# A change to a kernel

A Trainium2 kernel in raw Bass. Each change is traced through the code before it is run; then its result is given, and at the end why.

## The inputs

From the reference program:

~~~python
kernel_name = 'mk_adj_resnorm_d2_adj_r2_86e014'
~~~

The reference program's inputs, by name, type and shape:

~~~text
x: float32 [16, 512, 256]
adj: int32 [16, 512, 512]
L0_gnn_attn_w: float32 [3, 512]
L0_gnn_attn_b: float32 [3]
L0_gnn_W1: float32 [3, 256, 1024]
L0_gnn_b1: float32 [3, 1024]
L0_gnn_W2: float32 [3, 1024, 256]
L0_gnn_b2: float32 [3, 256]
L0_gnn_g1: float32 [3, 256]
L0_gnn_beta1: float32 [3, 256]
L0_gnn_g2: float32 [3, 256]
L0_gnn_beta2: float32 [3, 256]
L1_gnn_W: float32 [256, 256]
L1_gnn_a: float32 [512, 1]
~~~

## The kernel

This version passes the check below.

~~~python
import concourse.bass as bass
from concourse import mybir
from contextlib import ExitStack
B, N, D, F = 16, 512, 256, 1024
FFN_LAYERS = 3
LAST = FFN_LAYERS
LAYERS = FFN_LAYERS + 1
P = 128
NT = N // P
DT = D // P
FT = F // P
EPS = 1e-5
SLOPE = 0.2
MASKED = 9e15
TOP = 16
STREAMS = LAYERS
ORDER = (2, 1, 0, 3)
ROUNDS = B + LAYERS - 1
SLOTS = ROUNDS * LAYERS
HIDDEN = 3
BODY = STREAMS * LAYERS
FIRST_STEP = -3
LOOP_FIRST = (LAYERS - 1) * LAYERS + 1
LOOP_COUNT = (SLOTS - LAYERS * (LAYERS - 1) - 3 - LOOP_FIRST) // BODY
def slot(j):
    if not 0 <= j < SLOTS:
        return None
    layer = ORDER[j % LAYERS]
    b = j // LAYERS - layer
    return (layer, b) if 0 <= b < B else None
def is_ffn(j):
    return slot(j) is not None and slot(j)[0] < FFN_LAYERS
def is_last(j):
    return slot(j) is not None and slot(j)[0] == LAST
def is_skip(j):
    return slot(j) is not None and slot(j)[0] == FFN_LAYERS - 1
def is_first(j):
    return slot(j) is not None and slot(j)[0] == 0
def is_any(j):
    return slot(j) is not None
def before(kind, j):
    return sum(1 for m in range(max(0, min(j, SLOTS))) if kind(m))
def hidden(k, f):
    return (FT * before(is_ffn, k) + f) % HIDDEN
def scores_at(k):
    return (4, 5) if is_last(k + 1) else (6, 7)
class Step:
    def __init__(self, k, turn=None):
        self.k, self.turn = k, turn
    def count(self, kind, j, per, extra=0):
        c = per * before(kind, j) + extra
        if self.turn is None:
            return c
        return self.turn * (per * (before(kind, LOOP_FIRST + BODY) - before(kind, LOOP_FIRST))) + c
    def batch(self, j):
        b = slot(j)[1]
        return b if self.turn is None else self.turn * STREAMS + b
def run_steps(engine, step):
    for k in range(FIRST_STEP, LOOP_FIRST):
        step(Step(k))
    with engine.Fori(0, LOOP_COUNT) as turn:
        for k in range(LOOP_FIRST, LOOP_FIRST + BODY):
            step(Step(k, turn))
    for k in range(LOOP_FIRST + LOOP_COUNT * BODY, SLOTS + 1):
        step(Step(k))
def gnn_kernel(nc, x, adj, attn_w, attn_b, W1, b1, W2, b2, g1, beta1, g2, beta2, W, a, out):
    f32, f32r, bf16, i32 = (mybir.dt.float32, mybir.dt.float32r, mybir.dt.bfloat16, mybir.dt.int32)
    ALU = mybir.AluOpType
    ACT = mybir.ActivationFunctionType
    x_v = x.rearrange("b (t p) d -> b p t d", p=P)
    out_v = out.rearrange("b (t p) d -> b p t d", p=P)
    adj_v = adj.rearrange("b (t p) j -> b p t j", p=P)
    ctx = ExitStack()
    with ctx:
        def sb(name, shape, dt=f32):
            return ctx.enter_context(nc.sbuf_tensor(name, shape, dt))
        def bank(name):
            return ctx.enter_context(nc.psum_tensor(name, [P, 512], f32))
        def sem(name):
            return ctx.enter_context(nc.semaphore(name))
        w1h = sb("w1h", [P, FFN_LAYERS, DT, F], f32r)
        w1l = sb("w1l", [P, FFN_LAYERS, DT, F], f32r)
        w2h = sb("w2h", [P, FFN_LAYERS, FT, D], f32r)
        w2l = sb("w2l", [P, FFN_LAYERS, FT, D], f32r)
        wg = sb("wg", [P, DT, D])
        attn_b_w = sb("attn_b_w", [P, FFN_LAYERS, 2, D])
        a_b = sb("a_b", [P, 2, D])
        b2_b = sb("b2_b", [P, FFN_LAYERS, D])
        g1_b = sb("g1_b", [P, FFN_LAYERS, D])
        beta1_b = sb("beta1_b", [P, FFN_LAYERS, D])
        g2_b = sb("g2_b", [P, FFN_LAYERS, D])
        beta2_b = sb("beta2_b", [P, FFN_LAYERS, D])
        attn_bias = sb("attn_bias", [P, FFN_LAYERS])
        b1_col = sb("b1_col", [P, FFN_LAYERS * FT])
        ident = sb("ident", [P, P])
        minus_half = sb("minus_half", [P, NT])
        waited = sb("waited", [P, NT])
        feat = [sb(f"feat{q}", [P, NT, D]) for q in range(STREAMS)]
        mask = [sb(f"mask{q}", [P, NT, N], bf16) for q in range(STREAMS)]
        wh = sb("wh", [P, NT, D])
        prob = [sb(f"prob{i}", [P, NT, N]) for i in range(2)]
        small = sb("small", [P, N])
        hid = [sb(f"hid{i}", [P, NT, D]) for i in range(2)]
        hTh = sb("hTh", [P, DT, N], f32r)
        hTl = sb("hTl", [P, DT, N], f32r)
        gf = sb("gf", [P, 2, N])
        gh = sb("gh", [P, HIDDEN, N], f32r)
        gl = sb("gl", [P, 2, N], f32r)
        dot = sb("dot", [P, 2, 2, NT])
        source = sb("source", [P, 2, NT])
        carrier = sb("carrier", [P, NT])
        low = sb("low", [P, 2, NT])
        den = sb("den", [P, 2, NT])
        rden = sb("rden", [P, NT])
        top = sb("top", [P, 2, TOP])
        stats = {n: sb(f"stats_{n}", [P, NT, 6]) for n in ("att", "fin", "ffn", "skip")}
        mom = {n: sb(f"mom_{n}", [P, NT, 2]) for n in ("att", "fin", "ffn", "skip")}
        veps = {n: sb(f"veps_{n}", [P, NT]) for n in ("att", "fin", "ffn", "skip")}
        rstd = {n: sb(f"rstd_{n}", [P, NT]) for n in ("att", "fin", "ffn", "skip")}
        tb = [bank(f"tb{i}") for i in range(2)]
        fb = [bank(f"fb{i}") for i in range(2)]
        yb = [bank(f"yb{i}") for i in range(2)]
        ab = [bank(f"ab{i}") for i in range(2)]
        sj = tb[0]
        consts_loaded = sem("consts_loaded")
        ident_ready = sem("ident_ready")
        weights_in = [sem(f"weights_in{i}") for i in range(2)]
        weights_hi = sem("weights_hi")
        weights_lo = sem("weights_lo")
        x_loaded = sem("x_loaded")
        adj_loaded = sem("adj_loaded")
        diag_loaded = sem("diag_loaded")
        skip_added = sem("skip_added")
        stored = sem("stored")
        hT_out = sem("hT_out")
        pT_out = sem("pT_out")
        agg_out = sem("agg_out")
        sj_out = sem("sj_out")
        up_out = sem("up_out")
        down_out = sem("down_out")
        xT_out = sem("xT_out")
        wh_out = sem("wh_out")
        hTh_done = sem("hTh_done")
        pT_copied = sem("pT_copied")
        small_done = sem("small_done")
        relu_done = sem("relu_done")
        exp_done = sem("exp_done")
        gelu_done = sem("gelu_done")
        xT_copied = sem("xT_copied")
        wh_copied = sem("wh_copied")
        elu_exp = sem("elu_exp")
        hTl_done = sem("hTl_done")
        gl_done = sem("gl_done")
        dots_done = sem("dots_done")
        masked_done = sem("masked_done")
        cut_done = sem("cut_done")
        elu_in = sem("elu_in")
        ab_read = sem("ab_read")
        att_var = sem("att_var")
        att_norm = sem("att_norm")
        fin_sum = sem("fin_sum")
        fin_var = sem("fin_var")
        fin_norm = sem("fin_norm")
        ffn_sum = sem("ffn_sum")
        ffn_var = sem("ffn_var")
        ffn_norm = sem("ffn_norm")
        skip_var = sem("skip_var")
        skip_norm = sem("skip_norm")
        mask_made = sem("mask_made")
        diag_made = sem("diag_made")
        score_made = sem("score_made")
        plus_b2 = sem("plus_b2")
        att_rstd = sem("att_rstd")
        fin_rstd = sem("fin_rstd")
        ffn_rstd = sem("ffn_rstd")
        skip_rstd = sem("skip_rstd")
        def stream(j):
            return slot(j)[1] % STREAMS
        chunks = []
        for l in range(FFN_LAYERS):
            for d in range(DT):
                chunks.append((W1[l].rearrange("(d p) n -> p d n", p=P)[:, d, :],
                               w1h[:, l, d, :], w1l[:, l, d, :]))
            for h in range(2):
                rows = slice(h * FT // 2, (h + 1) * FT // 2)
                chunks.append((W2[l].rearrange("(f p) n -> p f n", p=P)[:, rows, :],
                               w2h[:, l, rows, :].rearrange("p f n -> p (f n)"),
                               w2l[:, l, rows, :].rearrange("p f n -> p (f n)")))
        def staged(c):
            return hid[c % 2][:, :, :].rearrange("p t d -> p (t d)")
        def load_views():
            yield wg[:, :, :], W.rearrange("(d p) n -> p d n", p=P)
            yield attn_b_w[:, :, :, :].rearrange("p l s d -> p (l s d)"), attn_w.rearrange("l d -> (l d)")
            yield a_b[:, :, :].rearrange("p s d -> p (s d)"), a.rearrange("d o -> (d o)")
            for dst, src in ((b2_b, b2), (g1_b, g1), (beta1_b, beta1), (g2_b, g2), (beta2_b, beta2)):
                yield dst[:, :, :].rearrange("p l d -> p (l d)"), src.rearrange("l d -> (l d)")
            yield attn_bias[:, :], attn_b
        N_CONSTS = 10
        block = ctx.enter_context(nc.Block())
        @block.sync
        def _(sp):
            for n, (dst, src) in enumerate(load_views()):
                if n:
                    src = src.partition_broadcast(P)
                sp.dma_start(dst, src).then_inc(consts_loaded, 16)
            with nc.allow_non_contiguous_dma(reason="one small load of a bias, turned"):
                sp.dma_start(b1_col[:, :], b1.rearrange("l (f p) -> p (l f)", p=P)).then_inc(consts_loaded, 16)
            for c, (src, hi, lo) in enumerate(chunks):
                if c >= 2:
                    sp.wait_ge(weights_lo, c - 1)
                dst = staged(c)
                if len(src.shape) == 3:
                    dst = dst.rearrange("p (f n) -> p f n", n=D)
                sp.dma_start(dst, src).then_inc(weights_in[c % 2], 16)
            def step(s):
                k = s.k
                j = k + 3
                if is_first(j):
                    if is_last(k):
                        sp.wait_ge(fin_sum, s.count(is_last, k + 1, 1))
                    elif before(is_first, j):
                        sp.wait_ge(dots_done, s.count(is_any, j - 3, 1))
                    sp.dma_start(feat[stream(j)][:, :, :], x_v[s.batch(j)]).then_inc(x_loaded, 16)
                if is_last(k - 1):
                    sp.wait_ge(fin_norm, s.count(is_last, k, 1))
                    sp.dma_start(out_v[s.batch(k - 1)], wh[:, :, :]).then_inc(stored, 16)
            run_steps(sp, step)
            sp.wait_ge(stored, 16 * B)
        @block.gpsimd
        def _(pool):
            g = nc.gpsimd
            g.memset(ident[:, :], 0.0).then_inc(ident_ready, 1)
            g.memset(minus_half[:, :], -0.5).then_inc(ident_ready, 1)
            pool.wait_ge(ident_ready, 2)
            g.affine_select(out=ident[:, :], in_=ident[:, :], compare_op=ALU.not_equal, fill=1.0,
                            base=0, pattern=[[-1, P]], channel_multiplier=1).then_inc(ident_ready, 1)
            pool.wait_ge(ident_ready, 3)
            pool.wait_ge(consts_loaded, 16 * N_CONSTS)
            def power(kind):
                return g.tensor_tensor(rstd[kind][:, :], veps[kind][:, :], minus_half[:, :], ALU.pow)
            def may_wait():
                g.tensor_tensor(waited[:, :], minus_half[:, :], minus_half[:, :], ALU.mult)
                pool.drain()
            def load_adjacency(s, j):
                if is_first(j):
                    if before(is_any, j - 2):
                        pool.wait_ge(masked_done, s.count(is_any, j - 2, NT))
                        may_wait()
                    g.dma_start(mask[stream(j)][:, :, :], adj_v[s.batch(j)]).then_inc(adj_loaded, 16)
                if is_last(j):
                    pool.wait_ge(masked_done, s.count(is_any, j - 6, NT))
                    may_wait()
                    for t in range(NT):
                        cols = slice(t * P, (t + 1) * P)
                        g.dma_start(mask[stream(j)][:, t, cols], adj_v[s.batch(j)][:, t, cols])\
                         .then_inc(diag_loaded, 16)
            def masks(s, j, t):
                if is_first(j):
                    if t == 0:
                        pool.wait_ge(adj_loaded, s.count(is_first, j + 1, 16))
                        may_wait()
                    tile = mask[stream(j)][:, t, :]
                    g.tensor_scalar(tile, tile, 0.0, -MASKED, ALU.is_le, ALU.mult)
                    pool.drain()
                    diag = mask[stream(j)][:, t, t * P:(t + 1) * P]
                    g.affine_select(out=diag, in_=diag, compare_op=ALU.not_equal, fill=0.0, base=0,
                                    pattern=[[-1, P]], channel_multiplier=1).then_inc(mask_made, 1)
                if is_last(j):
                    if t == 0:
                        pool.wait_ge(diag_loaded, s.count(is_last, j + 1, 16 * NT))
                        may_wait()
                    diag = mask[stream(j)][:, t, t * P:(t + 1) * P]
                    g.tensor_scalar(diag, diag, 0.0, -MASKED, ALU.is_le, ALU.mult).then_inc(diag_made, 1)
            def score_sum(s, j, t):
                pool.wait_ge(relu_done, s.count(is_any, j, NT, t + 1))
                p = prob[j % 2][:, t, :]
                g.tensor_tensor(p, p, small[:, :], ALU.add).then_inc(score_made, 1)
            def step(s):
                k = s.k
                if is_ffn(k):
                    l = slot(k)[0]
                    pool.wait_ge(hT_out, s.count(is_ffn, k + 1, DT))
                    h = hid[k % 2][:, :, :]
                    bias = b2_b[:, l:l + 1, :].to_broadcast([P, NT, D])
                    g.tensor_tensor(h, h, bias, ALU.add).then_inc(plus_b2, 1)
                if is_last(k - 1):
                    pool.wait_ge(fin_var, s.count(is_last, k, 1))
                    power("fin").then_inc(fin_rstd, 1)
                if is_skip(k - 2):
                    pool.wait_ge(skip_var, s.count(is_skip, k - 1, 1))
                    power("skip").then_inc(skip_rstd, 1)
                if is_ffn(k - 1):
                    pool.wait_ge(ffn_var, s.count(is_ffn, k, 1))
                    power("ffn").then_inc(ffn_rstd, 1)
                load_adjacency(s, k + 4)
                if is_skip(k - 1):
                    pool.wait_ge(ffn_norm, s.count(is_ffn, k, 1))
                    may_wait()
                    g.dma_start(feat[stream(k - 1)][:, :, :], x_v[s.batch(k - 1)], accum_op=ALU.add)\
                     .then_inc(skip_added, 16)
                masks(s, k + 3, 0)
                masks(s, k + 3, 1)
                if is_ffn(k + 1):
                    pool.wait_ge(att_var, s.count(is_ffn, k + 2, 1))
                    power("att").then_inc(att_rstd, 1)
                masks(s, k + 3, 2)
                masks(s, k + 3, 3)
                if is_any(k + 2):
                    for t in range(NT):
                        score_sum(s, k + 2, t)
            run_steps(pool, step)
        @block.scalar
        def _(act):
            ac = nc.scalar
            for c, (src, hi, lo) in enumerate(chunks):
                act.wait_ge(weights_in[c % 2], 16 * (c // 2 + 1))
                ac.activation(hi, staged(c), ACT.Copy).then_inc(weights_hi, 1)
            act.wait_ge(consts_loaded, 16 * N_CONSTS)
            def exponentials(s, j, t):
                act.wait_ge(masked_done, s.count(is_any, j, NT, t + 1))
                p = prob[j % 2][:, t, :]
                ac.activation(p, p, ACT.Exp, bias=low[:, j % 2, t:t + 1], scale=-1.0,
                              accum_out=den[:, j % 2, t:t + 1]).then_inc(exp_done, 1)
            def copy_pT(s, j, t):
                act.wait_ge(pT_out, s.count(is_any, j, NT, t + 1))
                bank = tb[1] if is_last(j) else tb[t % 2]
                ac.activation(prob[j % 2][:, t, :], bank[:, :], ACT.Copy).then_inc(pT_copied, 1)
            def source_scores(s, j, t):
                if t == 0:
                    act.wait_ge(sj_out, s.count(is_any, j + 1, 1))
                    if before(is_any, j):
                        act.wait_ge(score_made, s.count(is_any, j, NT))
                    ac.activation(small[:, :], sj[:, :], ACT.Copy, scale=SLOPE).then_inc(small_done, 1)
                    act.wait_ge(small_done, s.count(is_any, j + 1, 1))
                ac.activation(prob[j % 2][:, t, :], small[:, :], ACT.Relu, bias=source[:, j % 2, t:t + 1],
                              scale=(1.0 - SLOPE) / SLOPE).then_inc(relu_done, 1)
            def step(s):
                k = s.k
                for f in range(FT):
                    if is_ffn(k):
                        l = slot(k)[0]
                        act.wait_ge(up_out, s.count(is_ffn, k, FT, f + 1))
                        if f >= HIDDEN or before(is_ffn, k):
                            act.wait_ge(down_out, s.count(is_ffn, k, FT, f + 1 - HIDDEN))
                        if f >= 2 or before(is_ffn, k):
                            act.wait_ge(gl_done, s.count(is_ffn, k, FT, f - 1))
                        b, i = b1_col[:, l * FT + f:l * FT + f + 1], hidden(k, f)
                        ac.activation(gh[:, i, :], fb[f % 2][:, :], ACT.Gelu, bias=b)
                        ac.activation(gf[:, f % 2, :], fb[f % 2][:, :], ACT.Gelu, bias=b).then_inc(gelu_done, 1)
                    if is_any(k + 1) and f == 1 and not is_last(k):
                        for t in range(NT):
                            exponentials(s, k + 1, t)
                    if is_ffn(k + 1):
                        if f == 1:
                            copy_pT(s, k + 1, 0)
                            copy_pT(s, k + 1, 1)
                        if f in (2, 3):
                            copy_pT(s, k + 1, f)
                        if f == 6:
                            for d in range(DT):
                                act.wait_ge(hT_out, s.count(is_ffn, k + 1, DT, d + 1))
                                ac.activation(hTh[:, d, :], tb[d][:, :], ACT.Copy).then_inc(hTh_done, 1)
                    if is_last(k) and f == 1:
                        act.wait_ge(elu_in, s.count(is_last, k + 1, 1))
                        ac.activation(wh[:, :, :], wh[:, :, :], ACT.Exp).then_inc(elu_exp, 1)
                    if is_last(k + 1) and f >= 6:
                        copy_pT(s, k + 1, f - 6)
                    if is_any(k + 2) and f in scores_at(k):
                        n = f - scores_at(k)[0]
                        source_scores(s, k + 2, 2 * n)
                        source_scores(s, k + 2, 2 * n + 1)
                if is_last(k + 1):
                    if is_any(k + 2):
                        for t in range(NT):
                            exponentials(s, k + 2, t)
                    copy_pT(s, k + 1, 2)
                    copy_pT(s, k + 1, 3)
                j = k + 3
                if is_last(j):
                    for d in range(DT):
                        act.wait_ge(xT_out, s.count(is_last, j, DT, d + 1))
                        ac.activation(prob[j % 2][:, d, :], tb[d][:, :], ACT.Copy).then_inc(xT_copied, 1)
                    if before(is_last, j):
                        act.wait_ge(stored, s.count(is_last, j, 16))
                    for h in range(2):
                        act.wait_ge(wh_out, s.count(is_last, j, 2, h + 1))
                        rows = wh[:, 2 * h:2 * h + 2, :].rearrange("p t d -> p (t d)")
                        ac.activation(rows, ab[h][:, :], ACT.Copy).then_inc(wh_copied, 1)
            run_steps(act, step)
        @block.vector
        def _(dve):
            v = nc.vector
            for c, (src, hi, lo) in enumerate(chunks):
                dve.wait_ge(weights_hi, c + 1)
                v.tensor_tensor(lo, staged(c), hi.bitcast(f32), ALU.subtract).then_inc(weights_lo, 1)
            dve.wait_ge(consts_loaded, 16 * N_CONSTS)
            def moments(kind, rows, done):
                dve.drain()
                for t in range(NT):
                    v.bn_aggr(mom[kind][:, t, :], stats[kind][:, t, :])
                dve.drain()
                v.tensor_scalar(veps[kind][:, :], mom[kind][:, :, 1], EPS, None, ALU.add).then_inc(done, 1)
            def variance(kind, rows, done):
                dve.drain()
                for t in range(NT):
                    v.bn_stats(stats[kind][:, t, :], rows[:, t, :])
                moments(kind, rows, done)
            def centre(kind, rows, gamma):
                for t in range(NT):
                    v.scalar_tensor_tensor(out=rows[:, t, :], in0=rows[:, t, :], scalar=mom[kind][:, t, 0:1],
                                           in1=gamma, op0=ALU.subtract, op1=ALU.mult)
                dve.drain()
            def scale(kind, rows, dst, beta, done):
                for t in range(NT):
                    last = v.scalar_tensor_tensor(out=dst[:, t, :], in0=rows[:, t, :], scalar=rstd[kind][:, t:t + 1],
                                                  in1=beta, op0=ALU.mult, op1=ALU.add)
                last.then_inc(done, 1)
            def normalise(kind, rows, dst, done):
                for t in range(NT):
                    last = v.tensor_scalar(dst[:, t, :], rows[:, t, :], mom[kind][:, t, 0:1],
                                           rstd[kind][:, t:t + 1], ALU.subtract, ALU.mult)
                last.then_inc(done, 1)
            def cut(s, j, t):
                p, rest = prob[j % 2][:, t, :], ab[1][:, :]
                dve.wait_ge(exp_done, s.count(is_any, j, NT, t + 1))
                v.tensor_copy(carrier[:, t:t + 1], minus_half[:, t:t + 1])
                v.max(top[:, t % 2, 0:8], p)
                dve.drain()
                v.match_replace(rest, top[:, t % 2, 0:8], p, -1.0)
                dve.drain()
                v.max(top[:, t % 2, 8:16], rest)
                dve.drain()
                v.scalar_tensor_tensor(out=p, in0=p, scalar=top[:, t % 2, TOP - 1:TOP], in1=p,
                                       op0=ALU.is_ge, op1=ALU.mult).then_inc(cut_done, 1)
            def masked_scores(s, j, t):
                dve.wait_ge(score_made, s.count(is_any, j, NT, t + 1))
                if t == 0:
                    dve.wait_ge(mask_made, s.count(is_first, j + 1, NT))
                    if before(is_last, j + 1):
                        dve.wait_ge(diag_made, s.count(is_last, j + 1, NT))
                v.tensor_copy(carrier[:, t:t + 1], minus_half[:, t:t + 1])
                p = prob[j % 2][:, t, :]
                v.tensor_tensor_reduce(out=p, in0=p, in1=mask[stream(j)][:, t, :], scale=-1.0, scalar=3e38, op0=ALU.add,
                                       op1=ALU.min, accum_out=low[:, j % 2, t:t + 1]).then_inc(masked_done, 1)
            def dots(s, j, n):
                l = slot(j)[0]
                if l == LAST:
                    rows, vec = wh, a_b[:, n, :]
                    dve.wait_ge(wh_copied, s.count(is_last, j + 1, 2))
                else:
                    rows, vec = feat[stream(j)], attn_b_w[:, l, n, :]
                    if l == 0:
                        dve.wait_ge(x_loaded, s.count(is_first, j + 1, 16))
                for t in range(NT):
                    v.tensor_tensor_reduce(out=prob[j % 2][:, 2 * n + t // 2, t % 2 * D:(t % 2 + 1) * D],
                                           in0=rows[:, t, :], in1=vec, scale=1.0, scalar=0.0, op0=ALU.mult,
                                           op1=ALU.add, accum_out=dot[:, j % 2, n, t:t + 1])
                if n == 1:
                    dve.drain()
                    bias = 0.0 if l == LAST else attn_bias[:, l:l + 1]
                    v.tensor_scalar(source[:, j % 2, :], dot[:, j % 2, 0, :], bias, 1.0 - SLOPE,
                                    ALU.add, ALU.mult).then_inc(dots_done, 1)
            def attended(s, j, h):
                q, rows = stream(j), hid[j % 2]
                if h == 0:
                    dve.drain()
                    dve.wait_ge(exp_done, s.count(is_any, j + 1, NT))
                    v.reciprocal(rden[:, :], den[:, j % 2, :])
                    dve.drain()
                dve.wait_ge(agg_out, s.count(is_any, j, NT, 2 * h + 2))
                for t in (2 * h, 2 * h + 1):
                    got = ab[h][:, (t % 2) * D:(t % 2 + 1) * D]
                    if is_last(j):
                        last = v.tensor_scalar(rows[:, t, :], got, rden[:, t:t + 1], None, ALU.mult)
                    else:
                        last = v.scalar_tensor_tensor(out=rows[:, t, :], in0=got, scalar=rden[:, t:t + 1],
                                                      in1=feat[q][:, t, :], op0=ALU.mult, op1=ALU.add)
                last.then_inc(ab_read, 1)
                if not is_last(j):
                    dve.drain()
                    for t in (2 * h, 2 * h + 1):
                        v.bn_stats(stats["att"][:, t, :], rows[:, t, :])
            def step(s):
                k = s.k
                for f in range(FT):
                    if is_ffn(k):
                        dve.wait_ge(gelu_done, s.count(is_ffn, k, FT, f + 1))
                        if f >= 2 or before(is_ffn, k):
                            dve.wait_ge(down_out, s.count(is_ffn, k, FT, f - 1))
                        high = gh[:, hidden(k, f), :].bitcast(f32)
                        v.tensor_tensor(gl[:, f % 2, :], gf[:, f % 2, :], high, ALU.subtract)\
                         .then_inc(gl_done, 1)
                    if is_any(k + 1) and f < 2 and not is_last(k):
                        masked_scores(s, k + 1, 2 * f)
                        masked_scores(s, k + 1, 2 * f + 1)
                    if f == 0:
                        if is_ffn(k - 1):
                            h = hid[(k - 1) % 2]
                            dve.wait_ge(down_out, s.count(is_ffn, k, FT))
                            dve.wait_ge(plus_b2, s.count(is_ffn, k, 1))
                            for i in range(2):
                                rows = h[:, 2 * i:2 * i + 2, :].rearrange("p t d -> p (t d)")
                                v.tensor_tensor(rows, yb[i][:, :], rows, ALU.add).then_inc(ffn_sum, 1)
                        if is_last(k):
                            attended(s, k, 0)
                            attended(s, k, 1)
                            dve.drain()
                            v.tensor_scalar(wh[:, :, :], hid[k % 2][:, :, :], 0.0, None, ALU.min).then_inc(elu_in, 1)
                    if f == 1:
                        if is_ffn(k - 1):
                            variance("ffn", hid[(k - 1) % 2], ffn_var)
                        if is_last(k - 1):
                            dve.wait_ge(fin_rstd, s.count(is_last, k, 1))
                            normalise("fin", hid[(k - 1) % 2], wh, fin_norm)
                    if f == 2 and is_ffn(k - 1):
                        l, h = slot(k - 1)[0], hid[(k - 1) % 2]
                        centre("ffn", h, g2_b[:, l, :])
                        dve.wait_ge(ffn_rstd, s.count(is_ffn, k, 1))
                        scale("ffn", h, feat[stream(k - 1)], beta2_b[:, l, :], ffn_norm)
                        dve.drain()
                    if is_ffn(k + 1):
                        l, h = slot(k + 1)[0], hid[(k + 1) % 2]
                        if f == 3:
                            attended(s, k + 1, 0)
                        if f == 4:
                            attended(s, k + 1, 1)
                            moments("att", h, att_var)
                            centre("att", h, g1_b[:, l, :])
                        if f == 5:
                            dve.wait_ge(att_rstd, s.count(is_ffn, k + 2, 1))
                            scale("att", h, h, beta1_b[:, l, :], att_norm)
                        if f == 6:
                            for d in range(DT):
                                dve.wait_ge(hTh_done, s.count(is_ffn, k + 1, DT, d + 1))
                                v.tensor_tensor(hTl[:, d, :], tb[d][:, :], hTh[:, d, :].bitcast(f32), ALU.subtract)\
                                 .then_inc(hTl_done, 1)
                    if is_any(k + 2) and f in ((2, 3) if is_last(k + 1) else (3, 5)):
                        dots(s, k + 2, f // 3 if is_last(k + 1) else (f - 3) // 2)
                    if is_last(k + 1):
                        if 4 <= f:
                            cut(s, k + 1, f - 4)
                        if f in (6, 7) and is_any(k + 2):
                            masked_scores(s, k + 2, 2 * (f - 6))
                            masked_scores(s, k + 2, 2 * (f - 6) + 1)
                    if f == 6 and is_skip(k - 1):
                        q = stream(k - 1)
                        dve.wait_ge(skip_added, s.count(is_skip, k, 16))
                        v.tensor_copy(carrier[:, :], minus_half[:, :])
                        variance("skip", feat[q], skip_var)
                    if f == 5 and is_last(k):
                        h = hid[k % 2]
                        dve.wait_ge(elu_exp, s.count(is_last, k + 1, 1))
                        v.scalar_tensor_tensor(out=wh[:, :, :], in0=wh[:, :, :], scalar=-1.0,
                                               in1=feat[stream(k)][:, :, :], op0=ALU.add, op1=ALU.add)
                        dve.drain()
                        v.scalar_tensor_tensor(out=h[:, :, :], in0=h[:, :, :], scalar=0.0, in1=wh[:, :, :],
                                               op0=ALU.max, op1=ALU.add).then_inc(fin_sum, 1)
                    if f == 6 and is_last(k):
                        variance("fin", hid[k % 2], fin_var)
                    if f == 7 and is_skip(k - 3):
                        q = stream(k - 3)
                        dve.wait_ge(skip_rstd, s.count(is_skip, k - 2, 1))
                        normalise("skip", feat[q], feat[q], skip_norm)
            run_steps(dve, step)
        @block.tensor
        def _(pe):
            te = nc.tensor
            pe.wait_ge(ident_ready, 3)
            pe.wait_ge(consts_loaded, 16 * N_CONSTS)
            pe.wait_ge(weights_lo, len(chunks))
            def transpose4(dst, tiles):
                for n, tile in enumerate(tiles):
                    last = te.transpose(dst[:, n * P:(n + 1) * P], tile, ident[:, :])
                return last
            def targets(s, j):
                pe.wait_ge(dots_done, s.count(is_any, j + 1, 1))
                if is_ffn(j - 1):
                    pe.wait_ge(hTh_done, s.count(is_ffn, j - 1, DT, 1))
                    pe.wait_ge(hTl_done, s.count(is_ffn, j - 1, DT, 1))
                transpose4(sj, [dot[:, j % 2, 1, t:t + 1].to_broadcast([P, P]) for t in range(NT)])\
                    .then_inc(sj_out, 1)
            def turn(s, j, t):
                if is_last(j):
                    pe.wait_ge(cut_done, s.count(is_last, j, NT, t + 1))
                    if t:
                        pe.wait_ge(pT_copied, s.count(is_any, j, NT, t))
                else:
                    pe.wait_ge(exp_done, s.count(is_any, j, NT, t + 1))
                    if t >= 2:
                        pe.wait_ge(pT_copied, s.count(is_any, j, NT, t - 1))
                b = 1 if is_last(j) else t % 2
                transpose4(tb[b], [prob[j % 2][:, t, i * P:(i + 1) * P] for i in range(NT)]).then_inc(pT_out, 1)
            def aggregate(s, j, t):
                x_rows = wh if is_last(j) else feat[stream(j)]
                if t % 2 == 0:
                    if before(is_any, j):
                        pe.wait_ge(ab_read, s.count(is_any, j, 2))
                    if before(is_last, j + 2):
                        pe.wait_ge(wh_copied, s.count(is_last, j + 2, 2))
                pe.wait_ge(pT_copied, s.count(is_any, j, NT, t + 1))
                for i in range(NT):
                    last = te.matmul(ab[t // 2][:, (t % 2) * D:(t % 2 + 1) * D],
                                     prob[j % 2][:, t, i * P:(i + 1) * P], x_rows[:, i, :],
                                     start=(i == 0), stop=(i == NT - 1))
                last.then_inc(agg_out, 1)
            def up(s, k, f):
                l = slot(k)[0]
                if f >= 2 or before(is_ffn, k):
                    pe.wait_ge(gelu_done, s.count(is_ffn, k, FT, f - 1))
                cols = slice(f * P, (f + 1) * P)
                for n, (w, h) in enumerate([(w1h, hTh), (w1l, hTh), (w1h, hTl)]):
                    for d in range(DT):
                        if f == 0 and n != 1:
                            pe.wait_ge((hTh_done, None, hTl_done)[n], s.count(is_ffn, k, DT, d + 1))
                        last = te.matmul(fb[f % 2][:, :], w[:, l, d, cols], h[:, d, :],
                                         start=(n == 0 and d == 0), stop=(n == 2 and d == DT - 1))
                last.then_inc(up_out, 1)
            def down(s, k, f):
                l = slot(k)[0]
                pe.wait_ge(gl_done, s.count(is_ffn, k, FT, f + 1))
                for t in range(NT):
                    if f == 0 and t % 2 == 0 and before(is_ffn, k):
                        pe.wait_ge(ffn_sum, s.count(is_ffn, k, 2, t // 2 - 1))
                    rows = yb[t // 2][:, (t % 2) * D:(t % 2 + 1) * D]
                    for n, (g, w) in enumerate([(gh, w2h), (gh, w2l), (gl, w2h)]):
                        i = hidden(k, f) if g is gh else f % 2
                        last = te.matmul(rows, g[:, i, t * P:(t + 1) * P], w[:, l, f, :],
                                         start=(f == 0 and n == 0 and t % 2 == 0),
                                         stop=(f == FT - 1 and n == 2), skip_group_check=True)
                last.then_inc(down_out, 1)
            def features(s, j):
                q = stream(j)
                pe.wait_ge(skip_norm, s.count(is_skip, j - 3, 1))
                pe.wait_ge(small_done, s.count(is_any, j, 1))
                pe.wait_ge(ab_read, s.count(is_any, j - 1, 2))
                for d in range(DT):
                    transpose4(tb[d], [feat[q][:, t, d * P:(d + 1) * P] for t in range(NT)]).then_inc(xT_out, 1)
                for d in range(DT):
                    pe.wait_ge(xT_copied, s.count(is_last, j, DT, d + 1))
                for t in range(NT):
                    for d in range(DT):
                        last = te.matmul(ab[t // 2][:, (t % 2) * D:(t % 2 + 1) * D],
                                         prob[j % 2][:, d, t * P:(t + 1) * P], wg[:, d, :],
                                         start=(d == 0), stop=(d == DT - 1))
                    if t % 2:
                        last.then_inc(wh_out, 1)
            def step(s):
                k = s.k
                for f in range(FT):
                    if is_ffn(k + 1) and f in (2, 3):
                        turn(s, k + 1, f)
                    if is_ffn(k):
                        if f + 2 < FT:
                            up(s, k, f + 2)
                        down(s, k, f)
                    if is_ffn(k + 1):
                        if f == 1:
                            turn(s, k + 1, 0)
                            turn(s, k + 1, 1)
                        if 1 <= f <= 3:
                            aggregate(s, k + 1, f - 1)
                        if f == 3:
                            aggregate(s, k + 1, 3)
                        if f == 5:
                            pe.wait_ge(att_norm, s.count(is_ffn, k + 2, 1))
                            h = hid[(k + 1) % 2]
                            for d in range(DT):
                                transpose4(tb[d], [h[:, t, d * P:(d + 1) * P] for t in range(NT)]).then_inc(hT_out, 1)
                        if f == 6:
                            up(s, k + 1, 0)
                        if f == 7:
                            up(s, k + 1, 1)
                    if is_last(k + 1):
                        if f >= 5:
                            turn(s, k + 1, f - 5)
                        if f >= 6:
                            aggregate(s, k + 1, f - 6)
                    if f == scores_at(k)[0] and is_any(k + 2):
                        targets(s, k + 2)
                if is_last(k + 1):
                    turn(s, k + 1, 3)
                    aggregate(s, k + 1, 2)
                    aggregate(s, k + 1, 3)
                if is_last(k + 3):
                    features(s, k + 3)
            run_steps(pe, step)
_INS = ["x", "adj", "L0_gnn_attn_w", "L0_gnn_attn_b", "L0_gnn_W1", "L0_gnn_b1", "L0_gnn_W2", "L0_gnn_b2",
        "L0_gnn_g1", "L0_gnn_beta1", "L0_gnn_g2", "L0_gnn_beta2", "L1_gnn_W", "L1_gnn_a"]
_OUT = (B, N, D)
def kernel(**inputs):
    import numpy as np
    import concourse.bacc as bacc
    from concourse import mybir as mb
    from concourse.bass_utils import run_bass_kernel_spmd
    nc = bacc.Bacc("TRN2", target_bir_lowering=False, num_devices=1)
    arrays, args = {}, []
    for name in _INS:
        v = np.ascontiguousarray(inputs[name])
        arrays[f"in_{name}"] = v
        args.append(nc.dram_tensor(f"in_{name}", v.shape, mb.dt.from_np(v.dtype), kind="ExternalInput").ap())
    args.append(nc.dram_tensor("out_0", _OUT, mb.dt.float32, kind="ExternalOutput").ap())
    gnn_kernel(nc, *args)
    r = run_bass_kernel_spmd(nc, [arrays], core_ids=[0])
    return r.results[0]["out_0"]
~~~

## The check

Each version is built for the chip and then run in the instruction-level simulator with its race detector on. The run must end, and the outputs must be finite and agree with the reference within bounds. A version can fail by a data race, a semaphore race, a deadlock, NaN or inf, wrong values, a read of memory that it has not written, or a refusal by the build. The simulator fills memory that was never written with NaN and refuses most reads of bytes that still belong to an earlier tile.

## Change 1, to the kernel above

~~~diff
--- before.py
+++ after.py
@@ -20,8 +20,8 @@
 HIDDEN = 3
 BODY = STREAMS * LAYERS
 FIRST_STEP = -3
-LOOP_FIRST = (LAYERS - 1) * LAYERS + 1
-LOOP_COUNT = (SLOTS - LAYERS * (LAYERS - 1) - 3 - LOOP_FIRST) // BODY
+LOOP_FIRST = (LAYERS - 1) * LAYERS + 2
+LOOP_COUNT = (SLOTS - LAYERS * (LAYERS - 1) - 2 - LOOP_FIRST) // BODY
 def slot(j):
     if not 0 <= j < SLOTS:
         return None
@@ -43,7 +43,7 @@
 def hidden(k, f):
     return (FT * before(is_ffn, k) + f) % HIDDEN
 def scores_at(k):
-    return (4, 5) if is_last(k + 1) else (6, 7)
+    return 4 if is_last(k + 1) else 6
 class Step:
     def __init__(self, k, turn=None):
         self.k, self.turn = k, turn
@@ -108,7 +108,7 @@
         gl = sb("gl", [P, 2, N], f32r)
         dot = sb("dot", [P, 2, 2, NT])
         source = sb("source", [P, 2, NT])
-        carrier = sb("carrier", [P, NT])
+        carrier = sb("carrier", [P, 3, NT])
         low = sb("low", [P, 2, NT])
         den = sb("den", [P, 2, NT])
         rden = sb("rden", [P, NT])
@@ -298,13 +298,11 @@
                     may_wait()
                     g.dma_start(feat[stream(k - 1)][:, :, :], x_v[s.batch(k - 1)], accum_op=ALU.add)\
                      .then_inc(skip_added, 16)
-                masks(s, k + 3, 0)
-                masks(s, k + 3, 1)
+                for t in range(NT):
+                    masks(s, k + 2, t)
                 if is_ffn(k + 1):
                     pool.wait_ge(att_var, s.count(is_ffn, k + 2, 1))
                     power("att").then_inc(att_rstd, 1)
-                masks(s, k + 3, 2)
-                masks(s, k + 3, 3)
                 if is_any(k + 2):
                     for t in range(NT):
                         score_sum(s, k + 2, t)
@@ -350,6 +348,14 @@
                     if is_any(k + 1) and f == 1 and not is_last(k):
                         for t in range(NT):
                             exponentials(s, k + 1, t)
+                    j = k + 2
+                    if f == 1 and is_last(j):
+                        if before(is_last, j):
+                            act.wait_ge(stored, s.count(is_last, j, 16))
+                        for h in range(2):
+                            act.wait_ge(wh_out, s.count(is_last, j, 2, h + 1))
+                            rows = wh[:, 2 * h:2 * h + 2, :].rearrange("p t d -> p (t d)")
+                            ac.activation(rows, ab[h][:, :], ACT.Copy).then_inc(wh_copied, 1)
                     if is_ffn(k + 1):
                         if f == 1:
                             copy_pT(s, k + 1, 0)
@@ -365,10 +371,17 @@
                         ac.activation(wh[:, :, :], wh[:, :, :], ACT.Exp).then_inc(elu_exp, 1)
                     if is_last(k + 1) and f >= 6:
                         copy_pT(s, k + 1, f - 6)
-                    if is_any(k + 2) and f in scores_at(k):
-                        n = f - scores_at(k)[0]
-                        source_scores(s, k + 2, 2 * n)
-                        source_scores(s, k + 2, 2 * n + 1)
+                    if is_last(k + 1):
+                        if is_any(k + 2) and f in (4, 5):
+                            source_scores(s, k + 2, 2 * f - 8)
+                            source_scores(s, k + 2, 2 * f - 7)
+                    else:
+                        if is_any(k + 2) and f == 7:
+                            source_scores(s, k + 2, 0)
+                            source_scores(s, k + 2, 1)
+                    if f == 0 and is_any(k + 1) and not is_last(k):
+                        source_scores(s, k + 1, 2)
+                        source_scores(s, k + 1, 3)
                 if is_last(k + 1):
                     if is_any(k + 2):
                         for t in range(NT):
@@ -380,12 +393,6 @@
                     for d in range(DT):
                         act.wait_ge(xT_out, s.count(is_last, j, DT, d + 1))
                         ac.activation(prob[j % 2][:, d, :], tb[d][:, :], ACT.Copy).then_inc(xT_copied, 1)
-                    if before(is_last, j):
-                        act.wait_ge(stored, s.count(is_last, j, 16))
-                    for h in range(2):
-                        act.wait_ge(wh_out, s.count(is_last, j, 2, h + 1))
-                        rows = wh[:, 2 * h:2 * h + 2, :].rearrange("p t d -> p (t d)")
-                        ac.activation(rows, ab[h][:, :], ACT.Copy).then_inc(wh_copied, 1)
             run_steps(act, step)
         @block.vector
         def _(dve):
@@ -423,7 +430,7 @@
             def cut(s, j, t):
                 p, rest = prob[j % 2][:, t, :], ab[1][:, :]
                 dve.wait_ge(exp_done, s.count(is_any, j, NT, t + 1))
-                v.tensor_copy(carrier[:, t:t + 1], minus_half[:, t:t + 1])
+                v.tensor_copy(carrier[:, 0, t:t + 1], minus_half[:, t:t + 1])
                 v.max(top[:, t % 2, 0:8], p)
                 dve.drain()
                 v.match_replace(rest, top[:, t % 2, 0:8], p, -1.0)
@@ -438,7 +445,7 @@
                     dve.wait_ge(mask_made, s.count(is_first, j + 1, NT))
                     if before(is_last, j + 1):
                         dve.wait_ge(diag_made, s.count(is_last, j + 1, NT))
-                v.tensor_copy(carrier[:, t:t + 1], minus_half[:, t:t + 1])
+                v.tensor_copy(carrier[:, 1, t:t + 1], minus_half[:, t:t + 1])
                 p = prob[j % 2][:, t, :]
                 v.tensor_tensor_reduce(out=p, in0=p, in1=mask[stream(j)][:, t, :], scale=-1.0, scalar=3e38, op0=ALU.add,
                                        op1=ALU.min, accum_out=low[:, j % 2, t:t + 1]).then_inc(masked_done, 1)
@@ -490,9 +497,9 @@
                         high = gh[:, hidden(k, f), :].bitcast(f32)
                         v.tensor_tensor(gl[:, f % 2, :], gf[:, f % 2, :], high, ALU.subtract)\
                          .then_inc(gl_done, 1)
-                    if is_any(k + 1) and f < 2 and not is_last(k):
-                        masked_scores(s, k + 1, 2 * f)
-                        masked_scores(s, k + 1, 2 * f + 1)
+                    if is_any(k + 1) and f == 1 and not is_last(k):
+                        for t in range(NT):
+                            masked_scores(s, k + 1, t)
                     if f == 0:
                         if is_ffn(k - 1):
                             h = hid[(k - 1) % 2]
@@ -537,17 +544,19 @@
                     if is_any(k + 2) and f in ((2, 3) if is_last(k + 1) else (3, 5)):
                         dots(s, k + 2, f // 3 if is_last(k + 1) else (f - 3) // 2)
                     if is_last(k + 1):
-                        if 4 <= f:
-                            cut(s, k + 1, f - 4)
+                        if 3 <= f < 6:
+                            cut(s, k + 1, f - 3)
                         if f in (6, 7) and is_any(k + 2):
                             masked_scores(s, k + 2, 2 * (f - 6))
                             masked_scores(s, k + 2, 2 * (f - 6) + 1)
+                        if f == 7:
+                            cut(s, k + 1, 3)
                     if f == 6 and is_skip(k - 1):
                         q = stream(k - 1)
                         dve.wait_ge(skip_added, s.count(is_skip, k, 16))
-                        v.tensor_copy(carrier[:, :], minus_half[:, :])
+                        v.tensor_copy(carrier[:, 2, :], minus_half[:, :])
                         variance("skip", feat[q], skip_var)
-                    if f == 5 and is_last(k):
+                    if f == 6 and is_last(k):
                         h = hid[k % 2]
                         dve.wait_ge(elu_exp, s.count(is_last, k + 1, 1))
                         v.scalar_tensor_tensor(out=wh[:, :, :], in0=wh[:, :, :], scalar=-1.0,
@@ -555,7 +564,7 @@
                         dve.drain()
                         v.scalar_tensor_tensor(out=h[:, :, :], in0=h[:, :, :], scalar=0.0, in1=wh[:, :, :],
                                                op0=ALU.max, op1=ALU.add).then_inc(fin_sum, 1)
-                    if f == 6 and is_last(k):
+                    if f == 7 and is_last(k):
                         variance("fin", hid[k % 2], fin_var)
                     if f == 7 and is_skip(k - 3):
                         q = stream(k - 3)
@@ -628,13 +637,14 @@
                                          start=(f == 0 and n == 0 and t % 2 == 0),
                                          stop=(f == FT - 1 and n == 2), skip_group_check=True)
                 last.then_inc(down_out, 1)
-            def features(s, j):
+            def turn_features(s, j):
                 q = stream(j)
                 pe.wait_ge(skip_norm, s.count(is_skip, j - 3, 1))
                 pe.wait_ge(small_done, s.count(is_any, j, 1))
-                pe.wait_ge(ab_read, s.count(is_any, j - 1, 2))
                 for d in range(DT):
                     transpose4(tb[d], [feat[q][:, t, d * P:(d + 1) * P] for t in range(NT)]).then_inc(xT_out, 1)
+            def features(s, j):
+                pe.wait_ge(ab_read, s.count(is_any, j - 1, 2))
                 for d in range(DT):
                     pe.wait_ge(xT_copied, s.count(is_last, j, DT, d + 1))
                 for t in range(NT):
@@ -653,6 +663,8 @@
                         if f + 2 < FT:
                             up(s, k, f + 2)
                         down(s, k, f)
+                    if f == 0 and is_last(k + 2):
+                        features(s, k + 2)
                     if is_ffn(k + 1):
                         if f == 1:
                             turn(s, k + 1, 0)
@@ -675,14 +687,14 @@
                             turn(s, k + 1, f - 5)
                         if f >= 6:
                             aggregate(s, k + 1, f - 6)
-                    if f == scores_at(k)[0] and is_any(k + 2):
+                    if f == scores_at(k) and is_any(k + 2):
                         targets(s, k + 2)
                 if is_last(k + 1):
                     turn(s, k + 1, 3)
                     aggregate(s, k + 1, 2)
                     aggregate(s, k + 1, 3)
                 if is_last(k + 3):
-                    features(s, k + 3)
+                    turn_features(s, k + 3)
             run_steps(pe, step)
 _INS = ["x", "adj", "L0_gnn_attn_w", "L0_gnn_attn_b", "L0_gnn_W1", "L0_gnn_b1", "L0_gnn_W2", "L0_gnn_b2",
         "L0_gnn_g1", "L0_gnn_beta1", "L0_gnn_g2", "L0_gnn_beta2", "L1_gnn_W", "L1_gnn_a"]
~~~

### Trace

1. The diff in order.
 - LOOP_FIRST 13→14, and the 3 in LOOP_COUNT becomes 2. `scores_at` returns one number.
 - `carrier` becomes [P,3,NT].
 - Pool: all four `masks` calls move to slot k+2, before the `att_var` wait.
 - Act: the wh copies (`stored`, `wh_out`, `wh_copied`, ab[0..1]) move from the end of step j-3 to step j-2, f==1. Relus t=2,3 of ordinary slots move to the next step, f==0.
 - DVE: `masked_scores` moves wholly to f==1. Cuts run at f=3,4,5 and 7. The ELU end moves to f=6 and `variance("fin")` to f=7.
 - PE: `features` splits into `turn_features` (step j-3 end, tb) and `features` (step j-2, f==0, ab).

2. Loop bounds. SLOTS=76, so LOOP_COUNT=(76-12-2-14)//16=3. The loop covers 14..61 and the tail 62..76. Last slots are 15,19..75, first 2..62, skip 8..68. From 14 to 29 there are 16 any, 12 ffn, 4 last, 4 first and 4 skip. Counts at the lowest shifted index used, before(is_skip,13)=2, grow by 4 per turn (16,20,24,28). `hidden` shifts by 96, which is 0 mod 3. The furthest look-ahead is 61+4=65, still a real slot (layer 1, batch 15).

3. Do static conditions hold for every turn? `if before(is_last, j)` at j=k+2 is false only for j=15, k=13, which is now outside the loop. The next is j=19, k=17: true, waiting stored ≥16. With LOOP_FIRST left at 13 that wait would be missing in turns 1 and 2; the constant prevents it. In `masked_scores` at k=14, j=15, before(is_last,16)=1, so the diag wait is emitted. `aggregate` at j=15 also tests true.

4. Masks later: does DVE read too early? First slot j is masked at pool step j-2, and DVE reads it at step j-1 behind `mask_made` count(is_first, j+1, NT). The diagonal of last slot j is made at step j-2 and covered by `diag_made`. The reload of that stream, for first slot j+3 at pool step j-1, waits `masked_done` through slot j. Adjacency loads are issued at j-4, four steps apart per kind, each waited two steps later, so no two groups of one semaphore are in flight. Ordered.

5. Relu split: is every t issued once, in order? For k+1 last, f=4 gives 2f-8=0 and 1, and f=5 gives 2 and 3; step k+1 is last, so `not is_last(k)` suppresses a repeat. Otherwise f=7 gives 0,1 and step k+1, f==0 gives 2,3. First trip: slot 2 at step 0 f=7, then step 1 f=0. Slot 12: steps 10 and 11; slot 11 is empty, so is_last(11) is false. `small` is rewritten only at the next slot's t==0, behind `score_made` count(is_any,j,NT), which implies all four relus. `source[:, j%2]` is rewritten by dots(j+2) at DVE step j, after `masked_scores(j)` consumed the results.

6. Can the split deadlock? Pool's end of step k now needs act step k+1, f=0. That act point needs `up_out`(k+1,1), from PE step k f=6, hence `att_norm` and `att_rstd`, which pool raised earlier in step k. Its `down_out` and `gl_done` counts belong to the nearest ffn slot before k+1. For k%4==0 act also needs `xT_out` at the end of step k: `turn_features` waits skip_norm for skip slot k-4 (DVE step k-1 f=7) and small_done through slot k+2 (act step k f=7). None needs pool step k+1. DVE at step k+1, f=1 needs `gelu_done` f=1, issued by act before its exponentials. No cycle.

7. tb banks. `turn_features` writes tb[0] after `small_done` through slot j-1, whose Copy read sj. tb[1] last held hT of slot j-2; `up(s,k,0)` at f=6 waits `hTh_done` and `hTl_done` for both d, earlier on the same queue. The next tb writer is `turn(j-1,0)` at step j-2, f=1. Is xT read by then? `features` at f==0 waits `xT_copied` for both d first. Up and down at f=0 use fb and yb only. Closed.

8. prob[j%2] holds xT longer, from step j-3 end to step j-2 f=0. Slot j-2 is the same parity, but its aggregates precede the transposes on PE, and act's copy waits `xT_out`. The f=0 relus of slot j-1 use the other parity. `dots(j,0)` writes rows 0,1 at f=3 only after `wh_copied` ≥ count(is_last,j+1,2), hence after both `wh_out`.

9. ab banks. `features` waits `ab_read` through slot j-2 (attended at step j-3 f=3,4). Act then reads ab[0] while PE writes ab[1], which are separate banks. `aggregate(j-1)` at f=1 overwrites ab[0]: its guard before(is_last, j+1) counts slot j and waits `wh_copied`. Is this circular? Act at f==1 issues the wh copies before `copy_pT(k+1,0)`, and their producer is PE f=0. No cycle. For j=75, k=73 is not ffn, yet neither the features nor the copy branch depends on that.

10. wh. Its previous contents: fin_norm at DVE step j-3 f=1, then the store, then act waits `stored` (16 per output, one in flight). The PE reader of slot j waits `wh_copied`. Moving the ELU end to f=6 keeps `elu_exp`, and `fin_sum` still gates the x load into that feat stream. fin_var at f=7 feeds pool step k+1, and DVE normalises at step k+1 f=1 before attended(k+2) reuses hid.

11. Cuts. Cut 0 at f=3 waits `exp_done`, from act f=1. The scratch ab[1] was last read by attended of the previous slot on DVE itself, where slot j-1 exists; for j=67, 71 and 75 it was read by act's wh copy, covered by the `wh_copied` wait in `dots`. Cut 3 at f=7 follows `masked_scores(k+2)`, whose score sums need relus from act f=4,5, whose `sj_out` comes at PE f=4 from dots at DVE f=3, placed before cut 0. Could PE write ab[1] during cut 3? `aggregate(k+1,2)` stands after `turn(k+1,3)`, which waits the fourth `cut_done`; t=0,1 write ab[0]. Turn 3 waits the third `pT_copied`, at act's end after exponentials(k+2), whose `masked_done` comes before cut 3. Progress holds.

12. carrier is written only by DVE, and each repeated column has a drain between (dots n==1, cut, or moments). Space: weights 98304, other constants and vectors 26252, feat and mask 32768, wh 4096, prob 16384, small 2048, hid 8192, hTh/hTl 8192, gf/gh/gl 14336, minor tiles 992 with carrier at 48. The total is 211564 against about 212,800, leaving about 1,200 bytes; rounding of about sixteen minor tiles to 32 bytes stays inside.

13. Weighing. No fault was found. The riskiest new access is `features` writing ab and reading prob a step later. It is closed by `pe.wait_ge(ab_read, s.count(is_any, j - 1, 2))`, the `xT_copied` wait, and `wh_copied` before aggregate. The forecast is a pass.

Verdict before the run: it passes the check (chance of passing: 88 in 100).

### Result

The version passed the check.

## Why change 1 passed

A near version failed with a data race:

~~~text
RaceCondition: Single-core race (core 0)
WRITE(carrier) without proper synchronization with prior op WRITE(carrier) which is DVE instruction #808, but this WRITE is only synchronized with DVE instructions through #795.
Prior Instruction I-4820 : DVE TensorCopy wait:S[score_made]>=R[DVE_tmp_4817] out=[dt.float32@carrier_set+3:[[4, 128], [1, 1]]] in=[dt.float32@minus_half_set+3:[[4, 128], [1, 1]]] 
Current Instruction I-4823 : DVE TensorCopy wait:S[exp_done]>=R[DVE_tmp_4705] out=[dt.float32@carrier_set+3:[[4, 128], [1, 1]]] in=[dt.float32@minus_half_set+3:[[4, 128], [1, 1]]] 
~~~

From that version to this one:

~~~diff
--- before.py
+++ after.py
@@ -21,6 +21,6 @@
 BODY = STREAMS * LAYERS
 FIRST_STEP = -3
-LOOP_FIRST = (LAYERS - 1) * LAYERS + 1
-LOOP_COUNT = (SLOTS - LAYERS * (LAYERS - 1) - 3 - LOOP_FIRST) // BODY
+LOOP_FIRST = (LAYERS - 1) * LAYERS + 2
+LOOP_COUNT = (SLOTS - LAYERS * (LAYERS - 1) - 2 - LOOP_FIRST) // BODY
 def slot(j):
     if not 0 <= j < SLOTS:
@@ -109,5 +109,5 @@
         dot = sb("dot", [P, 2, 2, NT])
         source = sb("source", [P, 2, NT])
-        carrier = sb("carrier", [P, NT])
+        carrier = sb("carrier", [P, 3, NT])
         low = sb("low", [P, 2, NT])
         den = sb("den", [P, 2, NT])
@@ -431,5 +431,5 @@
                 p, rest = prob[j % 2][:, t, :], ab[1][:, :]
                 dve.wait_ge(exp_done, s.count(is_any, j, NT, t + 1))
-                v.tensor_copy(carrier[:, t:t + 1], minus_half[:, t:t + 1])
+                v.tensor_copy(carrier[:, 0, t:t + 1], minus_half[:, t:t + 1])
                 v.max(top[:, t % 2, 0:8], p)
                 dve.drain()
@@ -446,5 +446,5 @@
                     if before(is_last, j + 1):
                         dve.wait_ge(diag_made, s.count(is_last, j + 1, NT))
-                v.tensor_copy(carrier[:, t:t + 1], minus_half[:, t:t + 1])
+                v.tensor_copy(carrier[:, 1, t:t + 1], minus_half[:, t:t + 1])
                 p = prob[j % 2][:, t, :]
                 v.tensor_tensor_reduce(out=p, in0=p, in1=mask[stream(j)][:, t, :], scale=-1.0, scalar=3e38, op0=ALU.add,
@@ -555,5 +555,5 @@
                         q = stream(k - 1)
                         dve.wait_ge(skip_added, s.count(is_skip, k, 16))
-                        v.tensor_copy(carrier[:, :], minus_half[:, :])
+                        v.tensor_copy(carrier[:, 2, :], minus_half[:, :])
                         variance("skip", feat[q], skip_var)
                     if f == 6 and is_last(k):
~~~

The place that could most easily have broken is DVE at `f == 7` when `is_last(k + 1)`. There `masked_scores(s, k + 2, 3)` now runs just before `cut(s, k + 1, 3)`. Each opens with a `tensor_copy` into `carrier`, and only the reduce and a wait stand between the copies, with no drain.

With `carrier` shaped `[P, NT]` both copies write column 3. The near message shows this pair: I-4820 waits `score_made`, I-4823 waits `exp_done`, each out is `carrier_set+3`, one element wide. The later write is synchronized only through #795, while the earlier is #808. The wait on `exp_done` does not cover the DVE copy.

Now `carrier[:, 0, t:t + 1]` serves the cut and `carrier[:, 1, t:t + 1]` the masked scores, so the bytes differ. Repeats within a row are separated by the drains in `cut`, `dots` or `moments`.

In the kernel before the change, `cut` for t=3 came before `masked_scores` for t=2 and 3, and the drains inside `cut` followed its copy.

The rule, that two DVE writes to the same bytes need a drain or wait between them, comes from the message. The Trainium skill's VectorE page reports stale same-engine reads after writes and does not treat this write pair.

The new loop bounds also differ from the near version; the message says nothing of them.

On a chip. No chip run of this version is shown, and a pass in the simulator leaves that open.

The trace in hindsight. The forecast was right. Step 12 decided it, by stating that repeated `carrier` columns have a drain between. Step 11 noted that cut 3 "follows `masked_scores(k+2)`", yet neither step said that only the separate rows keep that adjacent pair apart, and step 13 named `features` as riskiest instead.

Step 7 misquotes: "`up(s,k,0)` at f=6" is `up(s, k + 1, 0)` in the code; its conclusion stands.

The space total recounts to 211564, leaving about 1,200 bytes. The rounding remark in step 12 was a guess, and the passing build settles it. The pass also settles the progress doubts of steps 6 and 11 in the simulator. Step 3's missing `stored` wait under the old bounds is right by the code but not run in isolation.

To carry over. When a change reorders two helpers on DVE that both write a small scratch tile, compare the exact columns of the now adjacent writes and look for a drain between them, even when the value is the same and nothing reads it.
